# A change to a kernel

A Trainium2 kernel in Tile for eight cores. Each change is traced through the code before it is run; then its result is given, and at the end why.

## The inputs

From the reference program:

~~~python
kernel_name = 'mk_prb_d1_jaxref_r8_6e9a6e'
~~~

The reference program's inputs, by name, type and shape, before any split over the cores:

~~~text
L0_attn_x: bfloat16 [16, 256, 256]
L0_attn_wq: bfloat16 [256, 256]
L0_attn_wk: bfloat16 [256, 256]
L0_attn_wv: bfloat16 [256, 256]
L0_attn_wo: bfloat16 [256, 256]
L0_attn_fq1_w: bfloat16 [16, 16]
L0_attn_fq1_b: bfloat16 [16]
L0_attn_fq2_w: bfloat16 [16, 16]
L0_attn_fq2_b: bfloat16 [16]
L0_attn_fk1_w: bfloat16 [16, 16]
L0_attn_fk1_b: bfloat16 [16]
L0_attn_fk2_w: bfloat16 [16, 16]
L0_attn_fk2_b: bfloat16 [16]
L0_attn_norm_w: bfloat16 [16]
L0_ffn_router_w: bfloat16 [8, 256]
L0_ffn_gate_w: bfloat16 [8, 512, 256]
L0_ffn_up_w: bfloat16 [8, 512, 256]
L0_ffn_down_w: bfloat16 [8, 256, 512]
~~~

## The kernel

This version passes the check below.

~~~python
from contextlib import ExitStack
from concourse import mybir
from concourse.kernels.custom_comms.operand import get_peer_info
from concourse.libnrt import PhysicalAddress
from concourse.replica_groups import logical_to_physical_core_id
BF = mybir.dt.bfloat16
F32 = mybir.dt.float32
ALU = mybir.AluOpType
ACTF = mybir.ActivationFunctionType
AX = mybir.AxisListType
ENG = mybir.EngineType
ALL = ("core_a", "core_b", "hbm")
GROUPS = [list(range(8))]
CAP = 128
WIN = 76
def input_shard_spec():
    return {
        "L0_attn_x": (ALL, None, None),
        "L0_ffn_gate_w": (ALL, None, None),
        "L0_ffn_up_w": (ALL, None, None),
        "L0_ffn_down_w": (ALL, None, None),
    }
def kernel(tc, ins, outs):
    nc = tc.nc
    V, S, G, T = nc.vector, nc.scalar, nc.gpsimd, nc.tensor
    x, out = ins["L0_attn_x"], outs[0]
    with tc.sbuf_pool(name="cst", bufs=1) as cp, tc.sbuf_pool(name="rot", bufs=2) as rp, tc.psum_pool(
        name="ps", bufs=4
    ) as pp, ExitStack() as es:
        order = es.enter_context(ExitStack())
        order.enter_context(tc.manual_schedule(engines={ENG.PE, ENG.DVE, ENG.Activation, ENG.Pool, ENG.SP}))
        def mm(shape, dt=F32):
            return pp.tile(shape, dt, name="mm", tag="mm", bufs=7)
        def sb(name, shape, dt=BF):
            return cp.tile(shape, dt, name=name)
        gw = sb("gw", [128, 4, 256])
        uw = sb("uw", [128, 4, 256])
        dw = sb("dw", [128, 2, 512])
        xs = sb("xs", [128, 4, 256])
        wn = sb("wn", [128, 4, 2, 256])
        fw = sb("fw", [16, 4, 16])
        fb = sb("fb", [16, 5])
        rw = sb("rw", [8, 256])
        nc.sync.dma_start(
            out=xs[:].rearrange("p (b s) d -> p b s d", b=2), in_=x[:, :, :].rearrange("b (s p) d -> p b s d", p=128)
        )
        S.dma_start(out=uw[:], in_=ins["L0_ffn_up_w"][0].rearrange("(a p) h -> p a h", p=128))
        nc.sync.dma_start(out=gw[:], in_=ins["L0_ffn_gate_w"][0].rearrange("(a p) h -> p a h", p=128))
        nc.sync.dma_start(out=rw[:], in_=ins["L0_ffn_router_w"][:, :])
        for i, n in enumerate(["fq1", "fq2", "fk1", "fk2"]):
            nc.sync.dma_start(out=fw[:, i, :], in_=ins[f"L0_attn_{n}_w"][:, :])
        for i, n in ((2, "wv"), (1, "wk"), (0, "wq"), (3, "wo")):
            (nc.sync if i == 3 else S).dma_start(
                out=wn[:, i], in_=ins[f"L0_attn_{n}"][:, :].rearrange("(a p) d -> p a d", p=128)
            )
        oall = [sb(f"oall{i}", [128, 8, 256]) for i in range(8)]
        ones = sb("ones", [128, 128])
        ident = sb("ident", [128, 128])
        rep = sb("rep", [16, 128])
        bd = sb("bd", [128, 128])
        bdq = sb("bdq", [128, 128])
        cmask = sb("cmask", [128, 64])
        upper = sb("upper", [128, 128])
        em4 = sb("em4", [128, 4], F32)
        emask = sb("emask", [128, 2], F32)
        lmask = sb("lmask", [128, 8, 8])
        mhalf = sb("mhalf", [128, 32], F32)
        slot = sb("slot", [128, CAP, 8])
        pslot = sb("pslot", [CAP, 1], F32)
        nupper = sb("nupper", [128, 128])
        last = sb("last", [1, 8])
        hot = sb("hot", [128, 4, CAP, 8])
        V.memset(ones[:], 1.0)
        V.memset(mhalf[:], -0.5)
        V.memset(em4[:], 1.0)
        V.memset(last[:], CAP - 1.0)
        V.memset(lmask[:], 1.0)
        for t in (2, 3):
            V.memset(oall[t][:], 0.0)
        def asel(o, i, pat, op, base, cm):
            G.affine_select(out=o, in_=i, pattern=pat, compare_op=op, fill=0.0, base=base, channel_multiplier=cm)
        asel(ident[:], ones[:], [[1, 128]], ALU.is_equal, 0, -1)
        G.dma_start(out=dw[:], in_=ins["L0_ffn_down_w"][0].rearrange("(a p) h -> p a h", p=128))
        for i, n in enumerate(["fq1_b", "fq2_b", "fk1_b", "fk2_b", "norm_w"]):
            G.dma_start(out=fb[:, i : i + 1], in_=ins[f"L0_attn_{n}"][:].unsqueeze(1))
        asel(rep[:], ones[0:16, :], [[0, 8], [1, 16]], ALU.is_equal, 0, -1)
        asel(bd[:], ones[:], [[-16, 8], [0, 16]], ALU.is_ge, 0, 1)
        asel(bd[:], bd[:], [[16, 8], [0, 16]], ALU.is_ge, 15, -1)
        def late_constants():
            asel(lmask[:], lmask[:], [[1, 8], [-1, 8]], ALU.is_gt, 0, 0)
            G.iota(slot[:], pattern=[[1, CAP], [0, 8]], base=1, channel_multiplier=0, allow_small_or_imprecise_dtypes=True)
            asel(upper[:], ones[:], [[1, 128]], ALU.is_gt, 0, -1)
            G.tensor_scalar_mul(nupper[:], upper[:], -1.0)
            for a in range(2):
                G.memset(vb[a * 64 : a * 64 + 64, :, :, 1 - a, :], 0.0)
            for t in range(2):
                G.memset(hot[:, t:4:2, slice(0, CAP - WIN) if t else slice(WIN, CAP)], 0.0)
            asel(em4[:], em4[:], [[-32, 4]], ALU.is_ge, 0, 1)
            asel(em4[:], em4[:], [[32, 4]], ALU.is_ge, 15, -1)
            G.iota(pslot[:], pattern=[[0, 1]], base=1, channel_multiplier=1, allow_small_or_imprecise_dtypes=True)
            for a in range(2):
                asel(cmask[a * 64 : a * 64 + 64, :], ones[a * 64 : a * 64 + 64, 0:64], [[1, 64]], ALU.is_ge, 0, -1)
        gum = sb("gum", [128, 4, 512])
        dm = sb("dm", [128, 4, 256])
        gua = sb("gua", [128, 8, 4, 512])
        da = sb("da", [128, 8, 4, 256])
        osb = sb("osb", [128, 4, 256])
        most = sb("most", [16, 1], F32)
        mosts = sb("mosts", [16, 8, 1], F32)
        def busy(n):
            ps = mm([128, 128])
            for _ in range(n):
                T.matmul(ps[:], lhsT=ones[:], rhs=ones[:], start=True, stop=True)
        st = sb("st", [128, 4, 6], F32)
        mv = sb("mv", [128, 4, 2], F32)
        rs = sb("rs", [128, 4], F32)
        nm = sb("nm", [128, 4], F32)
        nr = sb("nr", [128, 4], F32)
        xn = sb("xn", [128, 4, 256])
        xT = sb("xT", [128, 2, 512])
        xnT = sb("xnT", [128, 2, 512])
        rwT = sb("rwT", [128, 2, 8])
        nmsw = sb("nmsw", [128, 4, 8], F32)
        lg = sb("lg", [128, 4, 8], F32)
        pr = sb("pr", [128, 4, 8], F32)
        wk = sb("wk", [128, 4, 8], F32)
        wkb = sb("wkb", [128, 4, 8])
        keep = sb("keep", [128, 4, 8])
        slots = sb("slots", [128, 4, 8])
        mx = sb("mx", [128, 4], F32)
        sm = sb("sm", [128, 4], F32)
        gt = sb("gt", [128, 4, 8, 8])
        eq = sb("eq", [128, 4, 8, 8])
        ahead = sb("ahead", [128, 4, 8, 8], F32)
        def transposed(dst, src, eng):
            for k in range(2):
                ps = mm([128, 512], BF)
                for t in range(4):
                    T.transpose(ps[:, t * 128 : t * 128 + 128], src[:, t, k * 128 : k * 128 + 128], ident[:])
                eng[k](dst[:, k, :], ps[:])
        busy(22)
        for t in range(4):
            V.bn_stats(st[:, t, :], xs[:, t, :])
        for t in range(4):
            V.bn_aggr(mv[:, t, :], st[:, t, :])
        V.tensor_scalar_add(rs[:], mv[:, :, 1], 1e-5)
        G.tensor_tensor(out=rs[:], in0=rs[:], in1=mhalf[:, 0:4], op=ALU.pow)
        V.tensor_scalar_mul(nm[:], mv[:, :, 0], -1.0)
        transposed(xT, xs, (S.copy, V.tensor_copy))
        for w, src in enumerate((gw, uw)):
            for k in range(2):
                ps = mm([128, 512], BF)
                for a in range(4):
                    T.transpose(ps[:, a * 128 : a * 128 + 128], src[:, a, k * 128 : k * 128 + 128], ident[:])
                (V.tensor_copy if k else S.copy)(gum[:, w * 2 + k, :], ps[:])
        for c in range(2):
            ps = mm([128, 2, 256], BF)
            for a in range(2):
                for k in range(2):
                    T.transpose(
                        ps[:, a, k * 128 : k * 128 + 128],
                        dw[:, k, (2 * c + a) * 128 : (2 * c + a) * 128 + 128],
                        ident[:],
                    )
            (V.tensor_copy if c else S.copy)(dm[:, 2 * c : 2 * c + 2, :], ps[:])
        cc = es.enter_context(
            tc.collective(
                replica_groups=GROUPS, shared_outs=[gua[:], da[:], mosts[:]] + [o[:] for o in oall], sems=11
            )
        )
        def gather(dst, src, sem):
            i = cc.remote_dma_broadcast_einops(dst, src, remote_sem=sem, repeat="R p f -> S p R f")
            cc.wait_inc(sem, i, acquire=[dst])
        gather(gua[:].rearrange("p r a f -> p r (a f)"), gum[:].rearrange("p a f -> p (a f)"), cc.sems[0])
        gather(da[:].rearrange("p r a f -> p r (a f)"), dm[:].rearrange("p a f -> p (a f)"), cc.sems[1])
        ps = mm([128, 2, 8], BF)
        for k in range(2):
            T.transpose(ps[:, k, :], rw[:, k * 128 : k * 128 + 128], ident[0:8, 0:8])
        V.tensor_copy(rwT[:], ps[:])
        busy(6)
        V.tensor_tensor(out=nr[:], in0=nm[:], in1=rs[:], op=ALU.mult)
        psw = mm([128, 8])
        for k in range(2):
            T.matmul(psw[:], lhsT=ones[:], rhs=rwT[:, k], start=k == 0, stop=k == 1)
        psl = mm([128, 4, 8])
        for t in range(4):
            for k in range(2):
                T.matmul(psl[:, t], lhsT=xT[:, k, t * 128 : t * 128 + 128], rhs=rwT[:, k], start=k == 0, stop=k == 1)
        def wide(a):
            return a.unsqueeze(2).broadcast_to([128, 4, 8])
        def center():
            V.tensor_tensor(
                out=nmsw[:], in0=wide(nm[:]), in1=psw[:].unsqueeze(1).broadcast_to([128, 4, 8]), op=ALU.mult
            )
            V.tensor_tensor(out=lg[:], in0=psl[:], in1=nmsw[:], op=ALU.add)
        def choose(b):
            ts = slice(2 * b, 2 * b + 2)
            p, g, q = pr[:, ts], gt[:, ts], eq[:, ts]
            pj = p.unsqueeze(2).broadcast_to([128, 2, 8, 8])
            pe = p.unsqueeze(3).broadcast_to([128, 2, 8, 8])
            lm = lmask[:].unsqueeze(1).broadcast_to([128, 2, 8, 8])
            return [
                lambda: V.tensor_tensor(out=q, in0=pj, in1=pe, op=ALU.is_equal),
                lambda: V.tensor_tensor(out=g, in0=pj, in1=pe, op=ALU.is_gt),
                lambda: V.tensor_tensor(out=q, in0=q, in1=lm, op=ALU.mult),
                lambda: V.tensor_tensor(out=g, in0=g, in1=q, op=ALU.add),
                lambda: V.tensor_tensor(out=ahead[:, ts], in0=g, in1=pj, op=ALU.mult),
                lambda: V.tensor_reduce(out=wk[:, ts], in_=ahead[:, ts], axis=AX.X, op=ALU.add),
                lambda: V.tensor_single_scalar(keep[:, ts], wk[:, ts], 0.9, op=ALU.is_le),
                lambda: enlist(b),
                lambda: V.tensor_tensor(out=wkb[:, ts], in0=keep[:, ts], in1=p, op=ALU.mult),
            ]
        def enlist(b):
            ps = mm([128, 2, 8])
            T.matmul(ps[:, 0], lhsT=upper[:], rhs=keep[:, 2 * b], start=True, stop=True)
            T.matmul(ps[:, 1], lhsT=nupper[:], rhs=keep[:, 2 * b + 1], start=True, stop=False)
            T.matmul(ps[:, 1], lhsT=ones[0:1, :], rhs=last[:], start=False, stop=True)
            ts = slice(2 * b, 2 * b + 2)
            V.scalar_tensor_tensor(slots[:, ts], ps[:], 1.0, keep[:, ts], op0=ALU.add, op1=ALU.mult)
        slotT = sb("slotT", [16, 2, 128])
        rows = [nc.dram_tensor(f"slot_rows{b}", [16, 128], BF) for b in range(2)]
        every = sb("every", [CAP, 2, 16, 128])
        def tell(b):
            ps = mm([16, 128], BF)
            T.transpose(ps[:], slots[:, 2 * b : 2 * b + 2].rearrange("p t e -> p (t e)"), ident[:])
            V.tensor_copy(slotT[:, b], ps[:])
            nc.sync.dma_start(out=rows[b][:, :], in_=slotT[:, b])
            nc.sync.dma_start(out=every[:, b], in_=rows[b][:, :].unsqueeze(0).broadcast_to([CAP, 16, 128]))
        chain = iter(
            [
                center,
                lambda: V.tensor_tensor(out=lg[:], in0=lg[:], in1=wide(rs[:]), op=ALU.mult),
                lambda: V.tensor_reduce(out=mx[:], in_=lg[:], axis=AX.X, op=ALU.max),
                lambda: V.tensor_tensor(out=lg[:], in0=lg[:], in1=wide(mx[:]), op=ALU.subtract),
                lambda: S.activation(pr[:], lg[:], ACTF.Exp),
                lambda: V.tensor_reduce(out=sm[:], in_=pr[:], axis=AX.X, op=ALU.add),
                lambda: V.reciprocal(sm[:], sm[:]),
                lambda: V.tensor_tensor(out=pr[:], in0=pr[:], in1=wide(sm[:]), op=ALU.mult),
                *choose(0),
                *choose(1),
            ]
        )
        def router(n):
            for _ in range(n):
                next(chain)()
        frep = sb("frep", [16, 4, 8, 16])
        fbd = sb("fbd", [128, 4, 128])
        bias = sb("bias", [128, 5], F32)
        wt = sb("wt", [128, 5, 2, 256])
        wot = sb("wot", [128, 2, 256])
        q = sb("q", [128, 2, 512])
        kk = sb("kk", [128, 2, 512])
        qeo = sb("qeo", [128, 2, 2, 512])
        kt = sb("kt", [128, 4, 256])
        def fold(i, copy=S.copy):
            wi, f = ((0, 0), (0, 1), (1, 2), (1, 3), (2, None))[i]
            ps = mm([128, 2, 256])
            for k in range(2):
                for g in range(2):
                    T.matmul(
                        ps[:, k, g * 128 : g * 128 + 128],
                        lhsT=wn[:, wi, g, k * 128 : k * 128 + 128],
                        rhs=ident[:] if f is None else fbd[:, f],
                        start=True,
                        stop=True,
                    )
            copy(wt[:, i], ps[:])
        def project(dst, b, g):
            pa, pb = mm([128, 512]), mm([128, 512])
            for pt, i in ((pa, b), (pb, b + 1)):
                for k in range(2):
                    T.matmul(
                        pt[:],
                        lhsT=wt[:, i, k, g * 128 : g * 128 + 128],
                        rhs=xnT[:, k, :],
                        start=k == 0,
                        stop=k == 1,
                    )
            t1 = rp.tile([128, 512], BF, name="t1")
            S.activation(t1[:], pa[:], ACTF.Identity, bias=bias[:, b : b + 1])
            V.scalar_tensor_tensor(dst[:, g], pb[:], bias[:, b + 1 : b + 2], t1[:], op0=ALU.add, op1=ALU.mult)
        def values(t):
            ps = mm([128, 16, 16])
            for k in range(2):
                T.matmul(ps[:], lhsT=xnT[:, k, t * 128 : t * 128 + 128], rhs=wt[:, 4, k], start=k == 0, stop=k == 1)
            S.copy(vb[0:64, t, :, 0, :], ps[0:64])
            S.copy(vb[64:128, t, :, 1, :], ps[64:128])
        over = sb("over", [1, 1], mybir.dt.int32)
        def longest():
            ps = mm([16, 4, 8])
            for t in range(4):
                T.matmul(ps[:, t], lhsT=ones[:, 0:16], rhs=keep[:, t], start=True, stop=True)
            cnt = sb("cnt", [16, 4, 8], F32)
            pair = sb("pair", [16, 2, 8], F32)
            one_, two_ = sb("one_", [16, 1], F32), sb("two_", [16, 1], F32)
            V.tensor_copy(cnt[:], ps[:])
            V.tensor_tensor(out=pair[:], in0=cnt[:, 0:4:2], in1=cnt[:, 1:4:2], op=ALU.add)
            V.tensor_reduce(out=one_[:], in_=cnt[:], axis=AX.XY, op=ALU.max)
            V.tensor_reduce(out=two_[:], in_=pair[:], axis=AX.XY, op=ALU.max)
            V.scalar_tensor_tensor(most[:], one_[:], float(CAP - WIN), two_[:], op0=ALU.add, op1=ALU.max)
            gather(mosts[:], most[:], cc.sems[10])
        def overflow():
            V.tensor_reduce(out=over[:], in_=mosts[0:1], axis=AX.XY, op=ALU.max)
        spread = sb("spread", [CAP, 4, 8, 128])
        xe = sb("xe", [128, 2, 8, 2, CAP])
        ws = sb("ws", [CAP, 2, 8], F32)
        def window(t):
            return slice(CAP - WIN, CAP) if t % 2 else slice(0, WIN)
        def mark(t):
            w = window(t)
            V.tensor_tensor(
                out=hot[:, t, w],
                in0=slot[:, w],
                in1=slots[:, t].unsqueeze(1).broadcast_to([128, WIN, 8]),
                op=ALU.is_equal,
            )
        def route_x(b, e0):
            ps = mm([128, 2, 2, CAP])
            for e in range(2):
                for k in range(2):
                    for t in range(2):
                        w = window(t)
                        T.matmul(
                            ps[:, e, k, w],
                            lhsT=xn[:, 2 * b + t, k * 128 : k * 128 + 128],
                            rhs=hot[:, 2 * b + t, w, e0 + e],
                            start=e == 0 and k == 0 and t == 0,
                            stop=t == 1,
                            skip_group_check=True,
                        )
            (V.tensor_copy if e0 % 4 else S.copy)(xe[:, b, e0 : e0 + 2], ps[:])
        def route_w(b):
            ps = mm([CAP, 8])
            for e in range(8):
                for t in range(2):
                    T.matmul(
                        ps[:, e : e + 1],
                        lhsT=hot[:, 2 * b + t, :, e],
                        rhs=wkb[:, 2 * b + t, e : e + 1],
                        start=t == 0,
                        stop=t == 1,
                    )
            V.tensor_copy(ws[:, b], ps[:])
        def route_y(b):
            V.tensor_scalar(
                spread[:, 2 * b : 2 * b + 2].rearrange("p t e c -> p (t e) c"),
                every[:, b],
                pslot[:],
                None,
                op0=ALU.is_equal,
            )
        oT = sb("oT", [128, 2, 512])
        kvs = sb("kvs", [128, 2, 2, 3, 128])
        sT = sb("sT", [128, 2, 4, 2, 2, 2, 64])
        def states(b):
            for g in range(2):
                ps = mm([128, 3, 8, 16])
                for j in range(3):
                    for i in range(j + 1):
                        t, a = 2 * b + i // 2, i % 2
                        T.matmul(
                            ps[:, j],
                            lhsT=kt[:, t, g * 128 : g * 128 + 128],
                            rhs=vb[:, t, g * 8 : g * 8 + 8, a, :],
                            start=i == 0,
                            stop=i == j,
                        )
                V.tensor_tensor(
                    out=kvs[:, b, g],
                    in0=ps[:].rearrange("p j h e -> p j (h e)"),
                    in1=bd[:].unsqueeze(1).broadcast_to([128, 3, 128]),
                    op=ALU.mult,
                )
        def scores(b, half):
            pss = {r: mm([128, 2, 2, 2, 64]) for r in (2 * half, 2 * half + 1)}
            for tt in range(2):
                for g in range(2):
                    for a in range(2):
                        c0 = (2 * b + tt) * 128 + a * 64
                        for r in pss:
                            T.matmul(
                                pss[r][a * 64 : a * 64 + 64, tt, g],
                                lhsT=kk[r * 32 : r * 32 + 32, g, c0 : c0 + 64],
                                rhs=qeo[r * 32 : r * 32 + 32, g, :, c0 : c0 + 64],
                                start=True,
                                stop=True,
                            )
            for r in pss:
                V.tensor_tensor(
                    out=sT[:, b, r].rearrange("p a b c f -> p (a b c) f"),
                    in0=pss[r][:].rearrange("p a b c f -> p (a b c) f"),
                    in1=cmask[:].unsqueeze(1).broadcast_to([128, 8, 64]),
                    op=ALU.mult,
                )
        def heads(b):
            po = mm([128, 2, 16, 16])
            for tt in range(2):
                rows = po[tt * 64 : tt * 64 + 64]
                t = 2 * b + tt
                first = True
                for a in range(2):
                    j = 2 * tt + a
                    if j == 0:
                        continue
                    for g in range(2):
                        c0 = t * 128 + a * 64
                        T.matmul(
                            rows[:, a, g * 8 : g * 8 + 8],
                            lhsT=q[:, g, c0 : c0 + 64],
                            rhs=kvs[:, b, g, j - 1],
                            start=first,
                            stop=False,
                            skip_group_check=True,
                        )
                        first = False
                for h in range(16):
                    p, par = h // 2, h % 2
                    T.matmul(
                        rows[:, :, h, :],
                        lhsT=sT[:, b, p % 4, tt, p // 4, par, :],
                        rhs=vb[:, t, h],
                        start=False,
                        stop=h == 15,
                        skip_group_check=True,
                    )
            sq = rp.tile([128, 32, 16], F32, name="sq")
            ob = rp.tile([128, 32, 16], F32, name="ob")
            ms = rp.tile([128, 32], F32, name="ms")
            on = rp.tile([128, 2, 256], BF, name="on")
            pv = po[:].rearrange("p a h e -> p (a h) e")
            S.activation(sq[:], pv, ACTF.Square, scale=0.25)
            S.copy(ob[:], pv)
            V.tensor_reduce(out=ms[:], in_=sq[:], axis=AX.X, op=ALU.add)
            V.tensor_scalar_add(ms[:], ms[:], 1e-5)
            G.tensor_tensor(out=ms[:], in0=ms[:], in1=mhalf[:], op=ALU.pow)
            G.tensor_tensor(
                out=on[:].rearrange("p a (h e) -> p (a h) e", e=16),
                in0=ob[:],
                in1=ms[:].unsqueeze(2).broadcast_to([128, 32, 16]),
                op=ALU.mult,
            )
            return on
        def turn(b, on):
            ps = mm([128, 2, 2, 128], BF)
            for k in range(2):
                for a in range(2):
                    T.transpose(ps[:, k, a], on[:, a, k * 128 : k * 128 + 128], ident[:])
            for k in range(2):
                dst = oT[:, k, b * 256 : b * 256 + 256].rearrange("p (t a c) -> p a t c", t=2, a=2)
                V.tensor_copy(dst, ps[:, k].rearrange("p a (t c) -> p a t c", t=2))
        def hidden(e, xin):
            pg, pu = mm([128, 4, CAP]), mm([128, 4, CAP])
            for pt, o in ((pg, 0), (pu, 2)):
                for i in range(4):
                    for k in range(2):
                        T.matmul(
                            pt[:, i],
                            lhsT=gua[:, e, o + k, i * 128 : i * 128 + 128],
                            rhs=xin[:, k],
                            start=k == 0,
                            stop=k == 1,
                        )
            sg = rp.tile([128, 4, CAP], BF, name="sg")
            h = rp.tile([128, 4, CAP], BF, name="h", bufs=5)
            S.activation(sg[:], pg[:], ACTF.Silu)
            V.tensor_tensor(out=h[:], in0=pu[:], in1=sg[:], op=ALU.mult)
            return h
        def down(b, e, h):
            py = mm([CAP, 256])
            for i in range(4):
                T.matmul(py[:], lhsT=h[:, i], rhs=da[:, e, i], start=i == 0, stop=i == 3)
            y = rp.tile([CAP, 256], BF, name="y", bufs=5)
            S.activation(y[:], py[:], ACTF.Copy, scale=ws[:, b, e : e + 1])
            return y
        def scatter(b, e, y, acc):
            for t in range(2):
                T.matmul(
                    acc[:, t],
                    lhsT=spread[:, 2 * b + t, e],
                    rhs=y[:],
                    start=e == 0 and t == 0,
                    stop=e == 7,
                    skip_group_check=True,
                )
        def experts(b, after=()):
            acc = pp.tile([128, 2, 256], F32, name="acc", tag="acc", bufs=1)
            hs, ys = {}, {}
            back, lag = (3, 5) if b == 0 else (1, 2)
            for i in range(8 + lag):
                if i < 8:
                    hs[i] = hidden(i, xe[:, b, i])
                if 0 <= i - back < 8:
                    ys[i - back] = down(b, i - back, hs[i - back])
                if 0 <= i - lag:
                    scatter(b, i - lag, ys[i - lag], acc)
                for at, fn in after:
                    if at == i:
                        fn(acc)
            return acc
        def silu_table():
            one = sb("one", [1, 1], F32)
            S.activation(one[:], ones[0:1, 0:1], ACTF.Silu)
        def center_x(t):
            if t in (1, 2):
                S.activation(xn[:, t], xs[:, t], ACTF.Identity, bias=nr[:, t : t + 1], scale=rs[:, t : t + 1])
            else:
                G.tensor_scalar(xn[:, t], xs[:, t], nm[:, t : t + 1], rs[:, t : t + 1], op0=ALU.add, op1=ALU.mult)
        def queries(g):
            project(q, 0, g)
        def split_queries(g):
            for par in range(2):
                G.tensor_scalar_mul(qeo[:, g, par], q[:, g], emask[:, par : par + 1])
        def keys(t, copy):
            ps = mm([128, 2, 256], BF)
            for d in range(2):
                for g in range(2):
                    c0 = (t + d) * 128
                    T.transpose(ps[:, d, g * 128 : g * 128 + 128], kk[:, g, c0 : c0 + 128], ident[:])
            copy(kt[:, t : t + 2], ps[:])
        vb = sb("vb", [128, 4, 16, 2, 16])
        for t in (3, 2, 1, 0):
            center_x(t)
        S.copy(frep[:], fw[:].unsqueeze(2).broadcast_to([16, 4, 8, 16]))
        G.tensor_scalar_mul(bdq[:], bd[:], 0.25)
        late_constants()
        busy(4)
        router(1)
        router(3)
        psf = mm([128, 4, 128])
        for i in range(4):
            T.matmul(psf[:, i], lhsT=frep[:, i].rearrange("p a b -> p (a b)"), rhs=rep[:], start=True, stop=True)
        psb = mm([128, 5])
        T.matmul(psb[:], lhsT=rep[:], rhs=fb[:], start=True, stop=True)
        router(1)
        silu_table()
        transposed(xnT, xn, (V.tensor_copy, V.tensor_copy))
        V.tensor_tensor(
            out=fbd[:, 1:4], in0=psf[:, 1:4], in1=bd[:].unsqueeze(1).broadcast_to([128, 3, 128]), op=ALU.mult
        )
        router(1)
        V.tensor_copy(bias[:], psb[:])
        router(1)
        V.tensor_tensor(out=fbd[:, 0], in0=psf[:, 0], in1=bdq[:], op=ALU.mult)
        router(1)
        V.tensor_scalar_mul(bias[:, 0:1], bias[:, 0:1], 0.25)
        busy(6)
        fold(2)
        fold(3, V.tensor_copy)
        fold(4)
        fold(0)
        fold(1)
        router(5)
        project(kk, 2, 0)
        router(1)
        values(0)
        router(1)
        values(1)
        project(kk, 2, 1)
        router(1)
        mark(0)
        router(1)
        mark(1)
        queries(0)
        tell(0)
        values(2)
        values(3)
        queries(1)
        keys(0, S.copy)
        V.tensor_reduce(out=emask[:, 0:1], in_=em4[:], axis=AX.X, op=ALU.add)
        V.tensor_scalar(emask[:, 1:2], emask[:, 0:1], -1.0, 1.0, op0=ALU.mult, op1=ALU.add)
        split_queries(0)
        split_queries(1)
        for e in range(0, 8, 2):
            route_x(0, e)
        route_w(0)
        keys(2, V.tensor_copy)
        def weights_o():
            ps = mm([128, 2, 256], BF)
            for k in range(2):
                for o in range(2):
                    T.transpose(ps[:, k, o * 128 : o * 128 + 128], wn[:, 3, o, k * 128 : k * 128 + 128], ident[:])
            S.activation(wot[:], ps[:], ACTF.Copy, scale=bias[:, 4:5])
        on = {}
        def attend(b):
            on[b] = heads(b)
        ov = out[:, :, :].rearrange("(r b) (s p) d -> p b r s d", r=8, p=128)
        def project_out(b, acc, first):
            for t in range(2):
                for k in range(2):
                    T.matmul(
                        acc[:, t],
                        lhsT=oT[:, k, (2 * b + t) * 128 : (2 * b + t) * 128 + 128],
                        rhs=wot[:, k],
                        start=first and k == 0 and t == 0,
                        stop=False,
                        skip_group_check=True,
                    )
                T.matmul(
                    acc[:, t], lhsT=ident[:], rhs=xs[:, 2 * b + t], start=False, stop=first, skip_group_check=True
                )
        part = sb("part", [128, 2, 256], F32)
        def finish_first():
            ps = mm([128, 2, 256])
            project_out(0, ps, True)
            V.tensor_tensor(out=osb[:, 0:2], in0=ps[:], in1=part[:], op=ALU.add)
            for t in range(2):
                send(t, t)
        def store(t, o):
            for r in range(2):
                nc.sync.dma_start(
                    out=ov[:, t // 2, 4 * r : 4 * r + 4, t % 2], in_=oall[o][:, 4 * r : 4 * r + 4]
                )
        def send(t, o):
            gather(oall[o][:], osb[:, t], cc.sems[2 + o])
            store(t, o)
        def send_to_first(ts):
            def route(arm, r):
                node = arm.node_id_4
                at = arm.logical - arm.logical % 8
                src = PhysicalAddress.from_phys(logical_to_physical_core_id(at + r, node), node_id=node)
                dst = PhysicalAddress.from_phys(logical_to_physical_core_id(at, node), node_id=node)
                return get_peer_info(src, dst)
            for arm in tc.SwitchCoreId([ENG.Pool]):
                me = arm.logical % 8
                peer = route(arm, me)
                for t in ts:
                    cc.remote_dma(
                        oall[t][:, me],
                        osb[:, t],
                        remote_sem=cc.sems[2 + t],
                        pid=peer.peer_pid,
                        routing_id=peer.peer_routing_id,
                        dma_engine_mask=peer.peer_dma_mask,
                    )
                if me == 0:
                    for t in ts:
                        n = sum(route(arm, r).peer_dma_mask.bit_count() for r in range(8))
                        cc.wait_inc(cc.sems[2 + t], n, acquire=[oall[t][:]])
            for t in ts:
                store(t, t)
        acc = experts(
            0,
            (
                (0, lambda _: states(0)),
                (0, lambda _: router(3)),
                (1, lambda _: scores(0, 0)),
                (1, lambda _: router(4)),
                (2, lambda _: router(1)),
                (2, lambda _: scores(0, 1)),
                (3, lambda _: router(1)),
                (3, lambda _: route_y(0)),
                (3, lambda _: attend(0)),
                (3, lambda _: tell(1)),
                (4, lambda _: mark(2)),
                (4, lambda _: states(1)),
                (5, lambda _: mark(3)),
                (6, lambda _: route_x(1, 0)),
                (6, lambda _: scores(1, 0)),
                (7, lambda _: route_x(1, 2)),
                (8, lambda _: scores(1, 1)),
                (8, lambda _: route_w(1)),
                (9, lambda _: attend(1)),
                (9, lambda _: route_x(1, 4)),
            ),
        )
        S.copy(part[:], acc[:])
        acc = experts(
            1,
            (
                (0, lambda _: route_x(1, 6)),
                (0, lambda _: weights_o()),
                (1, lambda _: route_y(1)),
                (2, lambda _: turn(0, on[0])),
                (2, lambda _: longest()),
                (3, lambda _: finish_first()),
                (4, lambda _: turn(1, on[1])),
                (5, lambda acc: project_out(1, acc, False)),
                (6, lambda _: overflow()),
            ),
        )
        V.tensor_copy(osb[:, 2], acc[:, 0])
        S.copy(osb[:, 3], acc[:, 1])
        rv = nc.values_load(over[:], min_val=0, max_val=256, skip_runtime_bounds_check_because="a list counts 256 tokens")
        order.close()
        send_to_first((2, 3))
        with tc.If(rv > CAP):
            wkf = sb("wkf", [128, 4, 8], F32)
            total = sb("total", [128, 2, 256], F32)
            V.tensor_tensor(out=wkf[:], in0=keep[:], in1=pr[:], op=ALU.mult)
            for b in range(2):
                for t in range(2):
                    at = 2 * b + t
                    for e in range(8):
                        h = hidden(e, xnT[:, :, at * 128 : at * 128 + 128])
                        py = mm([128, 256])
                        for i in range(4):
                            T.matmul(py[:], lhsT=h[:, i], rhs=da[:, e, i], start=i == 0, stop=i == 3)
                        w = wkf[:, at, e : e + 1]
                        if e:
                            V.scalar_tensor_tensor(total[:, t], py[:], w, total[:, t], op0=ALU.mult, op1=ALU.add)
                        else:
                            V.tensor_scalar(total[:, t], py[:], w, None, op0=ALU.mult)
                ps = mm([128, 2, 256])
                project_out(b, ps, True)
                V.tensor_tensor(out=osb[:, 2 * b : 2 * b + 2], in0=ps[:], in1=total[:], op=ALU.add)
            for t in range(4):
                send(t, 4 + t)
~~~

## The check

Each version is built for the chip and then run in the instruction-level simulator with its race detector on. The run must end, and the outputs must be finite and agree with the reference within bounds. A version can fail by a data race, a semaphore race, a deadlock, NaN or inf, wrong values, a read of memory that it has not written, or a refusal by the build. The simulator fills memory that was never written with NaN and refuses most reads of bytes that still belong to an earlier tile. Tile gives a tile its slot at its first write; tiles of one tag take their slots in the order in which the code first writes them, while other ready work may be reordered; a deadlock over slots is found when the kernel is built. The race detector takes semaphore waits and drains, with what follows from them, as order. Queue order serves between TensorE's matmuls and transposes, except in the row-tile case below; on another engine it does not order a compute instruction's write after an earlier compute instruction's read, whatever the distance. It also counts as data races, when nothing orders them, two engines on one PSUM bank and 32-partition quadrant, reads included; two matmuls from different row tiles of one tiling mode into one bank and quadrant; and two Pool instructions in which different Q7 cores both read or both write the same 16 partitions, the cores being counted from each operand's start partition. A wait on an engine's compute instruction covers its earlier compute instructions. Most reads of SBUF or PSUM bytes last written under another tensor's name are refused, padding included.

## Change 1, to the kernel above

~~~diff
--- before.py
+++ after.py
@@ -1,3 +1,4 @@
+import math
 from contextlib import ExitStack
 from concourse import mybir
 from concourse.kernels.custom_comms.operand import get_peer_info
@@ -65,6 +66,9 @@
         emask = sb("emask", [128, 2], F32)
         lmask = sb("lmask", [128, 8, 8])
         mhalf = sb("mhalf", [128, 32], F32)
+        euler = sb("euler", [128, 4, 8], F32)
+        vb = sb("vb", [128, 4, 16, 2, 16])
+        one = sb("one", [1, 1], F32)
         slot = sb("slot", [128, CAP, 8])
         pslot = sb("pslot", [CAP, 1], F32)
         nupper = sb("nupper", [128, 128])
@@ -72,6 +76,14 @@
         hot = sb("hot", [128, 4, CAP, 8])
         V.memset(ones[:], 1.0)
         V.memset(mhalf[:], -0.5)
+        V.memset(euler[:], math.e)
+        S.activation(one[:], ones[0:1, 0:1], ACTF.Silu)
+        S.activation(
+            vb[:].rearrange("p t h a e -> p (t h a e)").rearrange("p (c d) -> p c d", d=128),
+            ones[:].unsqueeze(1).broadcast_to([128, 16, 128]),
+            ACTF.Copy,
+            scale=0.0,
+        )
         V.memset(em4[:], 1.0)
         V.memset(last[:], CAP - 1.0)
         V.memset(lmask[:], 1.0)
@@ -87,12 +99,9 @@
         asel(bd[:], ones[:], [[-16, 8], [0, 16]], ALU.is_ge, 0, 1)
         asel(bd[:], bd[:], [[16, 8], [0, 16]], ALU.is_ge, 15, -1)
         def late_constants():
-            asel(lmask[:], lmask[:], [[1, 8], [-1, 8]], ALU.is_gt, 0, 0)
             G.iota(slot[:], pattern=[[1, CAP], [0, 8]], base=1, channel_multiplier=0, allow_small_or_imprecise_dtypes=True)
             asel(upper[:], ones[:], [[1, 128]], ALU.is_gt, 0, -1)
             G.tensor_scalar_mul(nupper[:], upper[:], -1.0)
-            for a in range(2):
-                G.memset(vb[a * 64 : a * 64 + 64, :, :, 1 - a, :], 0.0)
             for t in range(2):
                 G.memset(hot[:, t:4:2, slice(0, CAP - WIN) if t else slice(WIN, CAP)], 0.0)
             asel(em4[:], em4[:], [[-32, 4]], ALU.is_ge, 0, 1)
@@ -163,6 +172,8 @@
                         ident[:],
                     )
             (V.tensor_copy if c else S.copy)(dm[:, 2 * c : 2 * c + 2, :], ps[:])
+        G.tensor_scalar_mul(bdq[:], bd[:], 0.25)
+        asel(lmask[:], lmask[:], [[1, 8], [-1, 8]], ALU.is_gt, 0, 0)
         cc = es.enter_context(
             tc.collective(
                 replica_groups=GROUPS, shared_outs=[gua[:], da[:], mosts[:]] + [o[:] for o in oall], sems=11
@@ -232,7 +243,7 @@
                 lambda: V.tensor_tensor(out=lg[:], in0=lg[:], in1=wide(rs[:]), op=ALU.mult),
                 lambda: V.tensor_reduce(out=mx[:], in_=lg[:], axis=AX.X, op=ALU.max),
                 lambda: V.tensor_tensor(out=lg[:], in0=lg[:], in1=wide(mx[:]), op=ALU.subtract),
-                lambda: S.activation(pr[:], lg[:], ACTF.Exp),
+                lambda: G.tensor_tensor(out=pr[:], in0=euler[:], in1=lg[:], op=ALU.pow),
                 lambda: V.tensor_reduce(out=sm[:], in_=pr[:], axis=AX.X, op=ALU.add),
                 lambda: V.reciprocal(sm[:], sm[:]),
                 lambda: V.tensor_tensor(out=pr[:], in0=pr[:], in1=wide(sm[:]), op=ALU.mult),
@@ -497,9 +508,6 @@
                     if at == i:
                         fn(acc)
             return acc
-        def silu_table():
-            one = sb("one", [1, 1], F32)
-            S.activation(one[:], ones[0:1, 0:1], ACTF.Silu)
         def center_x(t):
             if t in (1, 2):
                 S.activation(xn[:, t], xs[:, t], ACTF.Identity, bias=nr[:, t : t + 1], scale=rs[:, t : t + 1])
@@ -509,7 +517,7 @@
             project(q, 0, g)
         def split_queries(g):
             for par in range(2):
-                G.tensor_scalar_mul(qeo[:, g, par], q[:, g], emask[:, par : par + 1])
+                (G if par else V).tensor_scalar_mul(qeo[:, g, par], q[:, g], emask[:, par : par + 1])
         def keys(t, copy):
             ps = mm([128, 2, 256], BF)
             for d in range(2):
@@ -517,14 +525,11 @@
                     c0 = (t + d) * 128
                     T.transpose(ps[:, d, g * 128 : g * 128 + 128], kk[:, g, c0 : c0 + 128], ident[:])
             copy(kt[:, t : t + 2], ps[:])
-        vb = sb("vb", [128, 4, 16, 2, 16])
         for t in (3, 2, 1, 0):
             center_x(t)
-        S.copy(frep[:], fw[:].unsqueeze(2).broadcast_to([16, 4, 8, 16]))
-        G.tensor_scalar_mul(bdq[:], bd[:], 0.25)
-        late_constants()
-        busy(4)
+        fold(4)
         router(1)
+        V.tensor_copy(frep[:], fw[:].unsqueeze(2).broadcast_to([16, 4, 8, 16]))
         router(3)
         psf = mm([128, 4, 128])
         for i in range(4):
@@ -532,47 +537,46 @@
         psb = mm([128, 5])
         T.matmul(psb[:], lhsT=rep[:], rhs=fb[:], start=True, stop=True)
         router(1)
-        silu_table()
-        transposed(xnT, xn, (V.tensor_copy, V.tensor_copy))
+        late_constants()
         V.tensor_tensor(
             out=fbd[:, 1:4], in0=psf[:, 1:4], in1=bd[:].unsqueeze(1).broadcast_to([128, 3, 128]), op=ALU.mult
         )
+        V.tensor_tensor(out=fbd[:, 0], in0=psf[:, 0], in1=bdq[:], op=ALU.mult)
+        transposed(xnT, xn, (V.tensor_copy, V.tensor_copy))
+        busy(4)
+        fold(2)
+        fold(3)
         router(1)
         V.tensor_copy(bias[:], psb[:])
         router(1)
-        V.tensor_tensor(out=fbd[:, 0], in0=psf[:, 0], in1=bdq[:], op=ALU.mult)
+        V.tensor_scalar_mul(bias[:, 0:1], bias[:, 0:1], 0.25)
         router(1)
-        V.tensor_scalar_mul(bias[:, 0:1], bias[:, 0:1], 0.25)
-        busy(6)
-        fold(2)
-        fold(3, V.tensor_copy)
-        fold(4)
         fold(0)
         fold(1)
-        router(5)
+        values(0)
+        values(1)
+        router(2)
         project(kk, 2, 0)
+        router(3)
+        project(kk, 2, 1)
+        values(2)
+        values(3)
         router(1)
-        values(0)
-        router(1)
-        values(1)
-        project(kk, 2, 1)
+        queries(0)
         router(1)
         mark(0)
         router(1)
         mark(1)
-        queries(0)
+        queries(1)
         tell(0)
-        values(2)
-        values(3)
-        queries(1)
-        keys(0, S.copy)
         V.tensor_reduce(out=emask[:, 0:1], in_=em4[:], axis=AX.X, op=ALU.add)
         V.tensor_scalar(emask[:, 1:2], emask[:, 0:1], -1.0, 1.0, op0=ALU.mult, op1=ALU.add)
         split_queries(0)
-        split_queries(1)
+        keys(0, S.copy)
         for e in range(0, 8, 2):
             route_x(0, e)
         route_w(0)
+        split_queries(1)
         keys(2, V.tensor_copy)
         def weights_o():
             ps = mm([128, 2, 256], BF)
~~~

### Trace

1. The diff in order.
 - `import math`.
 - New constants: `euler` [128,4,8] F32, and `vb`, `one` declared earlier.
 - V fills `euler`. ScalarE writes `one` by Silu and zeroes all of `vb` by a Copy of `ones` at `scale=0.0`.
 - `late_constants` loses the `lmask` select and the two `vb` memsets. `bdq` and the `lmask` select now run on Pool before the collective.
 - Exp on ScalarE becomes `G.tensor_tensor(... in0=euler, in1=lg, op=ALU.pow)`.
 - `silu_table` goes.
 - `split_queries` uses V for par 0.
 - The middle section is reordered: `fold(4)` first, `frep` on V, `late_constants` after the fifth router step, then folds, values, projections, queries, marks and router counts rearranged. Tag `mm` (7 slots) is involved.

2. `vb` zeroing. The view `p t h a e -> p (t h a e)` is 4*16*2*16 = 2048 elements, cut as 16 x 128, and the input is `ones` broadcast to [128,16,128]. Shapes agree. `ones` is memset above, and 1.0 * 0.0 = 0. Are the non-written halves covered? `values(t)` writes rows 0-63 with a=0 and rows 64-127 with a=1, on the same ScalarE. The remaining halves hold the zeros from this Copy, under the name `vb`. Same-engine write after write is traced by Tile as a dependency. Closed.

3. `euler`, pow and Pool. `euler` is SBUF F32 and V writes it near the top. `lg` and `pr` are SBUF, so Pool touches no PSUM. The exponent is logit minus max, at most 0, so e**x lies in (0,1]. The kernel already uses `ALU.pow` on Pool for `rs`. `lg` comes from V at the subtract step and is read by Pool afterwards; that cross-engine dependency is tracked. Closed.

4. Moved constants. `bdq` reads `bd`, finished by two `asel` calls above; `lmask` was memset by V above. `upper` and `nupper` are written in `late_constants`, after five router steps and before any `enlist`. `hot` side strips and `slot` are written there too, before the marks. `em4` is read by the V reduce after the marks. Nothing reads any of these earlier.

5. `mm` slots. Could `psb` be held too long? After `psb` come two `transposed` tiles, `busy(4)`, `fold(2)`, `fold(3)`: six live at most including `psb`, and then `V.tensor_copy(bias[:], psb[:])` frees it. `fold(0)` and `fold(1)` follow. Seven slots hold this. `psf` is read by both `fbd` writes before those tiles. `fold(4)` comes while `psw` and `psl` are held, three tiles. No cycle here.

6. Router counts, since the number of `router` calls in the section changed. The chain list holds 8 steps (0 center, 1 rs, 2 max, 3 subtract, 4 pow, 5 sum, 6 reciprocal, 7 mult), then `choose(0)` at 8 to 16: 8 eq, 9 gt, 10 lmask mult, 11 add, 12 `ahead`, 13 reduce, 14 `keep`, 15 `enlist(0)`, 16 `wkb`. `choose(1)` is 17 to 25, so 26 steps.

7. New calls before the folds: `router(1)`, `router(3)`, `router(1)` give 5; then one before the `bias` copy, one after it, one after the `bias` scaling: 8, steps 0-7. The old code made 8 there as well.

8. From there the old code ran `router(5)`, then `router(1)` three times, then `mark(0)`: 8+5+3 = 16 calls, the last being step 15, `enlist(0)`. The new code runs `router(2)` (steps 8, 9), `router(3)` (10, 11, 12), `router(1)` after `values(3)` (13), `queries(0)`, `router(1)` (14), then `mark(0)`. That is 15 calls. The diff removes `router(5)` and one `router(1)`, six steps, and adds 2+3, five.

9. What does `mark(0)` read? `in1=slots[:, t].unsqueeze(1).broadcast_to([128, WIN, 8])` with t=0. The only writer of `slots` is `V.scalar_tensor_tensor(slots[:, ts], ...)` in `enlist`, step 15. At `mark(0)` the last traced step is 14, `keep`. Could the scheduler place the write first? `tc.manual_schedule` covers DVE, both instructions are on it, and a dependency tracker taking code order sees this read before the write. So `slots[:,0]` holds bytes nothing has written.

10. The next `router(1)` is step 15, so `enlist(0)` comes after `mark(0)` and `mark(1)` reads written slots. `route_w(0)` then reads `wkb[:, 0..1]`, while step 16 has not run: it comes with the first `router(3)` in `experts(0)`. That is a second never-written read.

11. The tail. The later calls number 3+4+1+1 = 9, after 16 through `mark(1)`: 25 in all. Step 25, the `wkb` product of `choose(1)`, never runs, and `route_w(1)` reads `wkb[:, 2..3]` without any writer. Likewise `tell(1)` and `mark(2)` at i=3 and 4 follow call 25, step 24 = `enlist(1)`, so those are written.

12. Remaining places. `split_queries` on V writes `qeo[:, g, 0]`, read by `scores` later; `q` and `emask` are V products. `frep` on V reads `fw`, loaded by DMA, and precedes the `psf` matmuls. `values(0)` needs `wt[:,4]` from `fold(4)` and `xnT`, both earlier. None of these adds a fault.

13. Weighing. The never-written read in `mark(0)` follows from a call count in straight code, so it holds on every schedule, and it is met before the `wkb` reads. The forecast is a read of unwritten memory at `slots[:, 0]`.

Verdict before the run: it reads memory that it has not written, or goes out of bounds (chance of passing: 3 in 100).

### Result

The version was refused by the build.

~~~text
ValueError: Not enough space for pool "rot" with 21.75 kb per partition, max_allocated=0 in MemoryType.SB. There was 21.71875 kb per partition left
Pool allocated at kernel.py:34
~~~

## Trying a fix

The message says that pool `rot` needs 21.75 kb per partition and finds 21.71875 left, 0.03125 kb or 32 bytes too few. `vb` and `one` only moved. The one new tile in `cst` is `euler`, [128, 4, 8] F32: 4*8*4 = 128 bytes. The repair must give back at least 32. Every value is the same, so 8 floats, 32 bytes, broadcast over the four tiles suffice and keep the power on Pool; shrinking work tiles would touch more. A second fault waits behind it, as steps 8 and 9 found: 15 router calls precede `mark(0)`, so `enlist(0)`, step 15, has not written `slots`. The removed six calls came back as five. One more call in `router(3)` before `project(kk, 2, 1)` also restores `wkb` for `route_w(0)` and the total of 26.

~~~diff
--- before.py
+++ after.py
@@ -67,5 +67,5 @@
         lmask = sb("lmask", [128, 8, 8])
         mhalf = sb("mhalf", [128, 32], F32)
-        euler = sb("euler", [128, 4, 8], F32)
+        euler = sb("euler", [128, 8], F32)
         vb = sb("vb", [128, 4, 16, 2, 16])
         one = sb("one", [1, 1], F32)
@@ -244,5 +244,7 @@
                 lambda: V.tensor_reduce(out=mx[:], in_=lg[:], axis=AX.X, op=ALU.max),
                 lambda: V.tensor_tensor(out=lg[:], in0=lg[:], in1=wide(mx[:]), op=ALU.subtract),
-                lambda: G.tensor_tensor(out=pr[:], in0=euler[:], in1=lg[:], op=ALU.pow),
+                lambda: G.tensor_tensor(
+                    out=pr[:], in0=euler[:].unsqueeze(1).broadcast_to([128, 4, 8]), in1=lg[:], op=ALU.pow
+                ),
                 lambda: V.tensor_reduce(out=sm[:], in_=pr[:], axis=AX.X, op=ALU.add),
                 lambda: V.reciprocal(sm[:], sm[:]),
@@ -558,5 +560,5 @@
         router(2)
         project(kk, 2, 0)
-        router(3)
+        router(4)
         project(kk, 2, 1)
         values(2)
~~~

`euler` falls from 128 to 32 bytes, so 21.71875 + 0.09375 = 21.8125 kb remain against 21.75. The broadcast has the form already used for `psw`. The calls become 16 before `mark(0)`, 17 before `mark(1)` and 26 in all, so `slots` and both halves of `wkb` are written before their readers. The remaining risk is a further fault in the reordered middle, such as a slot cycle in `mm`, though code order frees each tile there. Chance of passing: 87 in 100.

The patched version passed the check.

The pass confirms that the smaller `euler` fits and that the outputs agree with the reference within the bounds; `pr` itself is not compared, and the check ran only in the simulator. The patch cures the fault, adds no order, and gives up no part of the change. `mhalf`, [128, 32] F32 holding one value, is another place: eight floats broadcast would also save 96 bytes. `router(4)` was not tested alone, so its need rests on the trace's count.

## Why change 1 failed

The rule is one of space: both SBUF pools must fit in one partition's room together, and a rotating tag costs its size times its `bufs`, whether or not its slots are ever busy at once. That the build enforces this comes from the message.

In bytes, `rot` asks for 22272. Without `euler`, 22368 would be left. The passing kernel was protected only by that spare of 96 bytes, less than one tile of 128.

On a chip. The build refuses this version, so no program exists and nothing reaches a chip.

The trace in hindsight. The place no step visited is the space total. Step 1 lists `euler` [128,4,8] F32, and step 3 checks only its memory, dtype, writer and values. That its size was harmless was assumed unchecked.

Added from the printed shapes in 32-byte units, the `cst` tiles come to 190592 bytes with `euler`. With 22272 for `rot` that is 212864, against about 208 KiB (212992) usable by the Trainium skill's SBUF page. The sum is 128 bytes below that round figure; the message's own space is 160 bytes smaller. The exact verdict thus needs the builder's figure, but the margin was plainly critical.

Step 13 ranked the unwritten `slots` read first, although a build refusal precedes any run. The counts in steps 6 to 11 recount correctly. No run shows that second fault by itself, and the patched version does not have it.

To carry over. When a change adds even one small constant tile to a kernel whose pools nearly fill SBUF, add up every pool in bytes, multiplying each rotating tile by its `bufs`, before tracing the dataflow.
